# A change to a kernel

A Trainium2 kernel in Tile for eight cores. Each change is traced through the code before it is run; then its result is given, and at the end why.

## The inputs

From the reference program:

~~~python
kernel_name = 'mk_flamingo_gated_d2_seqx_r8_74ca0c'
~~~

The reference program's inputs, by name, type and shape, before any split over the cores:

~~~text
x: bfloat16 [128, 64, 128]
ctx_1024: bfloat16 [128, 64, 128]
g_xattn: bfloat16 [2]
g_ffn: bfloat16 [2]
L0_xattn_Wq: bfloat16 [128, 128]
L0_xattn_bq: bfloat16 [128]
L0_xattn_Wk: bfloat16 [128, 128]
L0_xattn_bk: bfloat16 [128]
L0_xattn_Wv: bfloat16 [128, 128]
L0_xattn_bv: bfloat16 [128]
L0_xattn_Wo: bfloat16 [128, 128]
L0_xattn_bo: bfloat16 [128]
L0_ffn_W1: bfloat16 [8, 128, 512]
L0_ffn_b1: bfloat16 [8, 512]
L0_ffn_W2: bfloat16 [8, 512, 128]
L0_ffn_b2: bfloat16 [8, 128]
L1_xattn_W_vk: bfloat16 [128, 128]
L1_xattn_b_vk: bfloat16 [128]
L1_xattn_W_lk: bfloat16 [128, 128]
L1_xattn_b_lk: bfloat16 [128]
L1_xattn_W_vv: bfloat16 [128, 128]
L1_xattn_b_vv: bfloat16 [128]
L1_xattn_W_lv: bfloat16 [128, 128]
L1_xattn_b_lv: bfloat16 [128]
L1_ffn_gate_w: bfloat16 [8, 128]
L1_ffn_gate_bias: bfloat16 [8]
L1_ffn_w1: bfloat16 [8, 128, 128]
L1_ffn_w3: bfloat16 [8, 128, 128]
L1_ffn_w2: bfloat16 [8, 128, 128]
L1_ffn_sw1: bfloat16 [256, 128]
L1_ffn_sw3: bfloat16 [256, 128]
L1_ffn_sw2: bfloat16 [128, 256]
~~~

## The kernel

This version passes the check below. Parts that the changes do not touch are left out, as marked.

~~~python
import re
import numpy as np
import concourse.tile as tile
from concourse import bass, mybir
from concourse.libnrt import PhysicalAddress, logical_to_physical_core_id
from concourse.kernels.custom_comms.operand import get_peer_info
from concourse.masks import make_identity
BF = mybir.dt.bfloat16
F16 = mybir.dt.float16
F32 = mybir.dt.float32
ACT = mybir.ActivationFunctionType
ALU = mybir.AluOpType
AX = mybir.AxisListType
ET = mybir.EngineType
NG = 4
T = 2
NE = 8
NX = NE + 2
NTH = 42
def input_shard_spec():
    s = (("core_a", "core_b", "hbm"), None, None)
    return {"x": s, "ctx_1024": s}
class Plan:
    def __init__(self, caps):
        self.ops, self.tiles, self.caps, self.acc = [], {}, caps, {}
    def tile(self, name, make, tag=None):
        self.tiles[name] = dict(make=make, tag=tag, users=[])
    def op(self, engs, fn, r=(), w=(), uses=(), lat=0.15, bias=0.0, key=None, table=None):
        if isinstance(engs, tuple):
            engs = [engs]
        o = dict(id=len(self.ops), engs=engs, fn=fn, deps={}, lat=lat, bias=bias, key=key, tiles=[], table=table, name=(list(w) + [""])[0])
        for n in r:
            a = self.acc.setdefault(n, ([], []))
            for p in a[0]:
                o["deps"][p["id"]] = p
        for n in w:
            a = self.acc.setdefault(n, ([], []))
            for p in a[0] + a[1]:
                o["deps"][p["id"]] = p
        for n in r:
            self.acc[n][1].append(o)
        for n in w:
            self.acc[n][0].append(o)
        for n in sorted(set(r) | set(w) | set(uses)):
            if n in self.tiles:
                o["tiles"].append(n)
                self.tiles[n]["users"].append(o)
        self.ops.append(o)
        return o
    def order(self):
        names = {"P": "PE", "A": "ACT", "V": "DVE", "G": "Pool", "S": "SP"}
        out = []
        for item in ORDER.split():
            i, e, where, fill = re.match(r"(\d+)([A-Z])([ca]?)(\d*)$", item).groups()
            o = self.ops[int(i)]
            o["eng"], o["where"], o["fill"] = names[e], where, int(fill or 0)
            assert o["eng"] in [e for e, _ in o["engs"]]
            out.append(o)
        assert len(out) == len(self.ops)
        return out
    def emit(self, order):
        env = {}
        for o in order:
            for n in o["tiles"]:
                if n not in env:
                    env[n] = self.tiles[n]["make"]()
                    if o["where"] == "" and "spare" in self.tiles[n]:
                        self.fill(self.tiles[n]["spare"](env[n]), o["fill"])
            if o["where"] == "c":
                self.fill(env["clk"][:], o["fill"])
            elif o["where"] == "a":
                self.fill(self.room, o["fill"], False)
            o["fn"](env, o["eng"])
    def fill(self, v, count, first=True):
        for _ in range(count):
            self.filler(v, first)
def kernel(tc, ins, outs):
    nc = tc.nc
    out = outs[0][:, :, :]
    ins = {k: v[(slice(None),) * len(v.shape)] for k, v in ins.items()}
    V, G, S_, PE = nc.vector, nc.gpsimd, nc.scalar, nc.tensor
    with (
        nc.allow_low_precision("16-bit operands, fp32 accumulation"),
        tc.sbuf_pool(name="const", bufs=1) as cp,
        tc.sbuf_pool(name="work", bufs=2) as wp,
        tc.psum_pool(name="ps", bufs=2) as pp,
        tc.tile_pool(name="scr", bufs=1, space=bass.MemoryType.DRAM) as dp,
    ):
        caps = {"mm": 2, "att": 2, "z": 3, "acc": 1,
                "P1": 3, "P2": 3, "MB": 2, "xe": 2, "Ym": 2, "GB": 2, "xgt": 2, "h": 6, "qkv": 4,
                "si": 3, "h3s": 2, "hh": 6, "hg": 3}
        plan = Plan(caps)
        cur = [None]
        def op(engs, fn, r=(), w=(), **k):
            o = plan.op(engs, fn, r, w, **k)
            o["group"] = cur[0]
            return o
        def wtile(shape, name, dt=BF):
            return cp.tile(shape, dt, name=name)
        def psum(name, tag, shape, dt=F32):
            n = 1
            for d in shape[1:]:
                n *= d
            n = n if dt == F32 else n // 2
            kept = {}
            def make():
                full = kept["full"] = pp.tile([128, 512], F32, name=tag, tag=tag, bufs=caps[tag])
                v = full[:, 0:n] if dt == F32 else full[:, 0:n].bitcast(dt)
                if len(shape) == 3:
                    v = v.rearrange("p (a b) -> p a b", a=shape[1])
                elif len(shape) == 4:
                    v = v.rearrange("p (a b c) -> p a b c", a=shape[1], b=shape[2])
                return v
            plan.tile(name, make, tag)
            plan.tiles[name]["spare"] = lambda v: kept["full"][:, 384:512]
        def sbuf(name, tag, shape, dt):
            bufs = caps.get(tag, NG)
            plan.tile(name, lambda: wp.tile(shape, dt, name=tag, tag=tag, bufs=bufs), tag if tag in caps else None)
        def mm(o, lhsT, rhs, start=True, stop=True):
            return PE.matmul(o, lhsT=lhsT, rhs=rhs, start=start, stop=stop, skip_group_check=True)
        def evac(o, i, e):
            if e == "ACT":
                S_.activation(o, i, ACT.Copy)
            else:
                V.tensor_copy(o, i)
        def dual(n, extra=0.0):
            return [("ACT", n * 0.833e-3 + 0.052 + extra), ("DVE", n * 1.042e-3 + 0.065)]
        def pe(cols):
            return ("PE", cols * 0.514e-3 + 0.004)
        def products(part, heads):
            return [("DVE", 0.065 + heads * 0.0667)] + ([("Pool", 0.05 + heads * 0.265)] if part else [])
        xr = ins["x"].flatten_outer_dims().rearrange("(n p) c -> p n c", p=128)
        cr = ins["ctx_1024"].flatten_outer_dims().rearrange("(n p) c -> p n c", p=128)
        xall = wtile([128, T * NG, 128], "xall")
        call = wtile([128, T * NG, 128], "call")
        nat = wtile([128, 8, 128], "nat")
        names = ["L0_xattn_Wq", "L0_xattn_Wk", "L0_xattn_Wv", "L0_xattn_Wo",
                 "L1_xattn_W_vk", "L1_xattn_W_lk", "L1_xattn_W_vv", "L1_xattn_W_lv"]
        bcol = wtile([128, 2], "bcol")
        wx = wtile([128, 3, 128], "wx", F16)
        brow = wtile([1, 4, 128], "brow")
        gts = wtile([128, 4], "gts")
        bob = wtile([128, 2, 128], "bob")
        for i in range(2):
            plan.tile(f"W1raw{i}", lambda: wp.tile([128, NE // 2, 512], BF, name="xgt", tag="xgt", bufs=caps["xgt"]), "xgt")
        for n, tag in (("w1", "GB"), ("w3", "GB"), ("w2", "Ym")):
            plan.tile(n, lambda tag=tag: wp.tile([128, NX, 128], BF, name=tag, tag=tag, bufs=caps[tag]), tag)
        W1 = wtile([128, NE, 512], "W1", F16)
        W2 = wtile([128, NE, 4, 128], "W2")
        b2p = wtile([128, T, 128], "b2p")
        gwn = wtile([128, 128], "gwn")
        gbias = wtile([128, NE], "gbias")
        ident = wtile([128, 128], "ident")
        id16 = wtile([128, 128], "id16", F16)
        sel = wtile([128, 16, 128], "sel", F16)
        mhalf = wtile([128, T], "mhalf", F32)
        A = wtile([128, 128], "A")
        ind = wtile([128, 128], "ind")
        neg = wtile([128, 128], "neg")
        thr = wtile([128, T, NTH], "thr", F32)
        Mpad = [wtile([128, 128], f"Mpad{g}", F16) for g in range(NG)]
        Gpad = [wtile([128, 128], f"Gpad{g}", F16) for g in range(NG)]
        land = nc.dram_tensor("land", [8, T * NG, 128, 128], BF)[:, :, :, :]
        tg = wtile([128, 4], "tg", F32)
        natc = wtile([128, 3, 128], "natc", F16)
        wkvT = wtile([128, 2, 128], "wkvT")
        woT = wtile([128, 128], "woT")
        Mf = wtile([128, 128], "Mf")
        wb = wtile([128, 1], "wb", F32)
        wvvT = wtile([128, 2, 128], "wvvT", F16)
        gwT = wtile([128, 128], "gwT")
        wT = {n: wtile([128, NX, 128], n) for n in ("w1T", "w3T", "w2T")}
        def const_ops():
            make_identity(nc, ident[:])
            G.tensor_copy(id16[:], ident[:])
            G.memset(mhalf[:], -0.5)
        BIG = 1.0e30
        HEADS = [(0, SPLIT), (SPLIT, 16)]
        loads = []
        issue = [0.0, 0.0]
        def dload(dst, src, name, kb, wide=True):
            i = issue[0]
            issue[0] = max(i, loads[-8] if len(loads) >= 8 else 0.0) + 0.38
            issue[1] = max(issue[0] + 0.65, issue[1]) + kb / (338.0 if wide else 180.0)
            loads.append(issue[1] + 0.95)
            o = op(("SP", issue[0] - i), lambda env, e: nc.sync.dma_start(out=dst(env) if callable(dst) else dst, in_=src),
                   w=[name], uses=[name[:2]], lat=loads[-1] - issue[0], key=-1000 + i)
            o["kind"] = ""
        op(("Pool", 0.9), lambda env, e: const_ops(), w=["ident", "id16"], key=-10)
        def fn(env, e):
            one = wp.tile([128, 1], F32, name="one")
            V.memset(one[:], 0.0)
            S_.activation(one[:], one[:], ACT.Exp)
        op(("ACT", 1.5), fn, w=["warm"], key=-10)
        clk = wtile([128, 128], "clk", F16)
        op(("DVE", 0.1), lambda env, e: V.memset(clk[:], 0.5), w=["clkw"], key=-900)["kind"] = ""
        psum("clk", "z", [128, 128])
        op(("PE", 3.0), lambda env, e: [mm(env["clk"][:], clk[:], clk[:]) for _ in range(28)], r=["clkw"], w=["clk"], key=-900)["kind"] = ""
        op(("DVE", 0.2), lambda env, e: V.memzero(wx[:]), w=["wx"], key=-10)
        op(("DVE", 0.3), lambda env, e: (V.memzero(b2p[:]), V.memzero(gwn[:])), w=["b2p0", "b2p1", "gwn"], key=-9)
        dload(xall[:, 0:T, :], xr[:, 0:T, :], "x0", 64, False)
        dload(nat[:, 0, :], ins[names[0]], "nat0", 32, False)
        dload(call[:, 0:T, :], cr[:, 0:T, :], "c0", 64, False)
        dload(nat[:, 1, :], ins[names[1]], "nat1", 32, False)
        for i, n in enumerate(["bq", "bk", "bv"]):
            dload(brow[:, i, :], ins["L0_xattn_" + n].unsqueeze(0), f"brow0{i}", 1)
        dload(nat[:, 2, :], ins[names[2]], "nat2", 32, False)
        dload(nat[:, 3, :], ins[names[3]], "nat3", 32, False)
        dload(xall[:, T:, :], xr[:, T:, :], "x1", 192, False)
        dload(call[:, T:, :], cr[:, T:, :], "c1", 192, False)
        dload(gts[:, 0:2], ins["g_xattn"].partition_broadcast(128), "gts0", 10)
        dload(gts[:, 2:4], ins["g_ffn"].partition_broadcast(128), "gts1", 10)
        dload(bob[:, 0, :], ins["L0_xattn_bo"].partition_broadcast(128), "bob0", 32, False)
        for i in range(2):
            dload(lambda env, i=i: env[f"W1raw{i}"][:], ins["L0_ffn_W1"][4 * i:4 * i + 4].rearrange("e c f -> c e f"), f"W1raw{i}", 512)
        for t in range(T):
            dload(b2p[t:2 * NE:2, t, :], ins["L0_ffn_b2"], f"b2p{t}", 2)
        for i in range(4, 8):
            dload(nat[:, i, :], ins[names[i]], f"nat{i}", 32, False)
        dload(bcol[:, 0:1], ins["L1_xattn_b_lk"].unsqueeze(1), "bcol0", 10)
        dload(bcol[:, 1:2], ins["L1_xattn_b_vk"].unsqueeze(1), "bcol1", 10)
        dload(brow[:, 3, :], ins["L1_xattn_b_vv"].unsqueeze(0), "brow3", 1)
        dload(bob[:, 1, :], ins["L1_xattn_b_lv"].partition_broadcast(128), "bob1", 32, False)
        dload(gwn[0:8, :], ins["L1_ffn_gate_w"], "gwn", 2)
        dload(gbias[:], ins["L1_ffn_gate_bias"].partition_broadcast(128), "gbias", 10)
        dload(W2[:], ins["L0_ffn_W2"].rearrange("e (k p) o -> p e k o", p=128), "W2", 1024, False)
        for n in ("w1", "w3"):
            dload(lambda env, n=n: env[n][:, 0:NE, :], ins["L1_ffn_" + n].rearrange("e i d -> i e d"), n, 256, False)
            dload(lambda env, n=n: env[n][:, NE:, :], ins["L1_ffn_s" + n].rearrange("(s i) d -> i s d", i=128), n + "s", 64, False)
        dload(lambda env: env["w2"][:, 0:NE, :], ins["L1_ffn_w2"].rearrange("e d i -> d e i"), "w2", 256, False)
        dload(lambda env: env["w2"][:, NE:, :], ins["L1_ffn_sw2"].rearrange("d (s i) -> d s i", i=128), "w2s", 64, False)
        def center(i, j, key):
            def fn(env, e):
                c0 = wp.tile([128, 1], F32, name="c0")
                V.tensor_copy(c0[:], nat[:, i, 0:1])
                V.tensor_scalar(natc[:, j, :], nat[:, i, :], c0[:], None, op0=ALU.subtract)
            op(("DVE", 0.4), fn, r=[f"nat{i}"], w=[f"natc{j}"], key=key)
        center(0, 0, -5)
        for nm_, lst in (("ptq", [0, 1]), ("ptv", [2, 3])):
            psum(nm_, "mm", [128, 4, 128], BF)
            def fn(env, e, nm_=nm_, lst=lst):
                for i in lst:
                    if i == 0:
                        PE.transpose(env[nm_][:, i % 2, :].bitcast(F16), natc[:, 0, :], id16[:])
                    else:
                        PE.transpose(env[nm_][:, i % 2, :], nat[:, i, :], ident[:])
            op(("PE", 0.22), fn, r=["natc0", "ident", "id16"] + [f"nat{i}" for i in lst], w=[nm_], key=-4)
        def fn(env, e):
            evac(wx[:, 0, :], env["ptq"][:, 0, :].bitcast(F16), e)
            evac(wkvT[:, 0, :], env["ptq"][:, 1, :], e)
        op([("DVE", 0.4), ("ACT", 0.33)], fn, r=["ptq"], w=["wx", "wkvT"], key=-4)
        def fn(env, e):
            V.tensor_copy(wx[0:1, 0:2, :], brow[:, 0:2, :])
            V.tensor_copy(wx[0:1, 2, :].rearrange("p (d e) -> p e d", d=8), brow[:, 2, :].rearrange("p (e d) -> p e d", d=8))
        op(("DVE", 0.3), fn, r=["brow00", "brow01", "brow02"], w=["wx"], key=-4)
        def fn(env, e):
            evac(wkvT[:, 1, :].rearrange("p (d e) -> p e d", d=8), env["ptv"][:, 0, :].rearrange("p (e d) -> p e d", d=8), e)
            evac(woT[:], env["ptv"][:, 1, :], e)
        op([("DVE", 0.4), ("ACT", 0.33)], fn, r=["ptv"], w=["wkvT", "woT"], key=-4)
        def fn(env, e):
            S_.activation(tg[:], gts[:], ACT.Tanh)
        op(("ACT", 0.1), fn, r=["gts0", "gts1"], w=["tg"], key=-1)
        def fn(env, e):
            V.tensor_scalar(tg[:, 2:3], tg[:, 2:3], 0.5, None, op0=ALU.mult)
            V.tensor_scalar(bob[:, 0, :], bob[:, 0, :], tg[:, 0:1], None, op0=ALU.mult)
        op(("DVE", 0.25), fn, r=["bob0"], w=["tg", "bob0"], key=-1)
        def fn(env, e):
            V.tensor_copy(A[:], ident[:])
            V.memset(A[0:1, :], -1.0)
            V.memset(A[0:1, 0:1], 0.0)
        op(("DVE", 0.35), fn, r=["ident"], w=["A"], key=0)
# ... lines 272 to 277 left out
        def fn(env, e):
            for j in range(NTH):
                k = j - 17
                v = float(k) if k >= 1 else float(np.nextafter(np.float32(k - 1), np.float32(1e9)))
                G.memset(thr[:, :, j:j + 1], v)
# ... lines 283 to 285 left out
        def fn(env, e):
            V.memzero(ind[:])
            V.memset(ind[0:1, 0:64], 1.0)
            V.memset(ind[32:33, 64:128], 1.0)
            V.memzero(neg[:])
            V.memset(neg[0:1, 64:128], -BIG)
            V.memset(neg[32:33, 0:64], -BIG)
# ... lines 293 to 299 left out
        def fn(env, e):
            pf = env["pf"]
            mm(pf[:, 0:128], nat[:, 5, :], natc[:, 1, :])
            mm(pf[:, 128:129], natc[:, 1, :], bcol[:, 0:1])
            mm(pf[:, 129:130], nat[:, 5, :], bcol[:, 1:2])
        op(("PE", 0.2), fn, r=["nat5", "natc1", "bcol0", "bcol1"], w=["pf"], key=16)
        def fn(env, e):
            pf = env["pf"]
            V.tensor_scalar(Mf[:], pf[:, 0:128], sc, None, op0=ALU.mult)
            V.tensor_scalar(Mf[:, 0:1], pf[:, 129:130], sc, None, op0=ALU.mult)
            V.tensor_scalar(wb[:], pf[:, 128:129], sc, None, op0=ALU.mult)
# ... lines 311 to 314 left out
        def fn(env, e):
            PE.transpose(env["ptx"][:, 0, :].bitcast(F16), natc[:, 2, :], id16[:])
            PE.transpose(env["ptx"][:, 1, :], nat[:, 7, :], ident[:])
        op(("PE", 0.15), fn, r=["natc2", "nat7", "ident", "id16"], w=["ptx"], key=17)
        def fn(env, e):
            V.tensor_copy(wvvT[:, 0, :], env["ptx"][:, 0, :].bitcast(F16))
            V.tensor_copy(wvvT[0:1, 0, :], brow[:, 3, :])
            V.tensor_copy(wvvT[:, 1, :], env["ptx"][:, 1, :])
# ... lines 323 to 329 left out
                def fn(env, e, a=a, b=b, pn=pn, sn=sn, cnt=cnt):
                    for j in range(a, b):
                        PE.transpose(env[pn][:, j - a, :], env[sn][:, j, :] if cnt > 1 else gwn[:], ident[:])
# ... lines 333 to 342 left out
            def stats(env, e):
                for t in range(T):
                    V.bn_stats(env[n + "st"][:, t, :], xin(env, t))
            op(("DVE", 0.41), stats, r=[xname], w=[n + "st"], lat=0.1)
            def aggr(env, e):
                for t in range(T):
                    V.bn_aggr(env[n + "mv"][:, t, :], env[n + "st"][:, t, :])
# ... lines 350 to 361 left out
                def norm(env, e, t=t):
                    rs, o, i = env[n + "rs"], env[n + "xn"][:, t, c:], xin(env, t)[:, c:]
                    if e == "ACT":
                        S_.activation(o, i, ACT.Identity, bias=rs[:, 1, t:t + 1], scale=rs[:, 0, t:t + 1])
                    else:
                        V.tensor_scalar(o, i, env[n + "mv"][:, t, 0:1], rs[:, 0, t:t + 1], op0=ALU.subtract, op1=ALU.mult)
                op([("ACT", 0.39), ("DVE", 0.25)], norm, r=[n + "rs", n + "rb", n + "mv", xname, n + "xn"], w=[f"{n}xn{t}"], bias=0.3)
        def flip(n, srcs, src, dst, tag, dt=F16, uses=()):
            psum(n + dst + "p", "mm", [128, T, 128], dt)
            sbuf(n + dst, tag, [128, T, 128], dt)
            def fn(env, e):
                for t in range(T):
                    PE.transpose(env[n + dst + "p"][:, t, :], src(env, t), (ident if dt == BF else id16)[:])
            op(pe(256), fn, r=srcs + ["ident", "id16"], w=[n + dst + "p"], uses=uses)
            op(dual(256), lambda env, e: evac(env[n + dst][:], env[n + dst + "p"][:], e), r=[n + dst + "p"], w=[n + dst])
        def attn0(g):
# ... lines 378 to 387 left out
            for t in range(T):
# ... lines 389 to 391 left out
                def fn(env, e, t=t, m=m):
                    pq = env[m + "pq"]
                    mm(pq[:], env[n + "xnT"][:, t, :], wx[:].rearrange("p a b -> p (a b)"), True, False)
                    mm(pq[:, 128:384], env[f"g{g}_ctxT"][:, t, :], wkvT[:].rearrange("p a b -> p (a b)"), False, True)
                op(pe(640), fn, r=[n + "xnT", f"g{g}_ctxT", "wx", "wkvT"], w=[m + "pq"], uses=["clk"] if g == 0 else [])
                op(dual(384), lambda env, e, m=m: evac(env[m + "qkv"][:], env[m + "pq"][:], e), r=[m + "pq"], w=[m + "qkv"])
                sbuf(m + "P1", "P1", [128, 256, 8], F16)
                for part, (a, b) in enumerate(HEADS):
                    def fn(env, e, m=m, a=a, b=b):
                        qkv = env[m + "qkv"]
                        q = qkv[:, 8 * a:8 * b].rearrange("p (h d) -> p h d", d=8).unsqueeze(2).to_broadcast([128, b - a, 16, 8])
                        k = qkv[:, 128:256].rearrange("p (e d) -> p e d", d=8).unsqueeze(1).to_broadcast([128, b - a, 16, 8])
                        (V if e == "DVE" else G).tensor_tensor(
                            env[m + "P1"][:, 16 * a:16 * b, :].rearrange("p (h e) d -> p h e d", e=16), q, k, op=ALU.mult)
# ... lines 406 to 411 left out
                        def fn(env, e, m=m, a=a, b=b):
                            P1 = env[m + "P1"][:, 16 * a:16 * b]
                            (V if e == "DVE" else G).tensor_tensor(P1[:, :, 0:4], P1[:, :, 0:4], P1[:, :, 4:8], op=ALU.add)
                        op([("DVE", 0.335), ("Pool", 1.1)], fn, r=[m + "P10"] + ([m + "P11"] if part else []),
                           w=[f"{m}P4{part}"], uses=[m + "P1"])
                def fn(env, e, m=m, n_=n_):
                    for d in range(n_):
                        mm(env[m + "S"][:], id16[:], env[m + "P1"][:, :, d], d == 0, d == n_ - 1)
# ... lines 420 to 424 left out
                op(pe(256), lambda env, e, m=m: mm(env[m + "S"][:].rearrange("p (h e) -> p h e", e=16), ident[:],
                                                  env[m + "nmx"][:].unsqueeze(2).to_broadcast([128, 16, 16]), False, True),
                   r=[m + "nmx"], w=[m + "S"])
                sbuf(m + "P2", "P2", [128, 16, 9, 16], F16)
# ... lines 429 to 432 left out
                    def fn(env, e, m=m, a=a, b=b):
                        P2 = env[m + "P2"][:, a:b]
                        w_ = P2[:, :, 8, :].unsqueeze(2).to_broadcast([128, b - a, 8, 16])
                        v = env[m + "qkv"][:, 256:384].rearrange("p (d e) -> p d e", e=16).unsqueeze(1).to_broadcast([128, b - a, 8, 16])
                        (V if e == "DVE" else G).tensor_tensor(P2[:, :, 0:8, :], w_, v, op=ALU.mult)
# ... lines 438 to 442 left out
                        def fn(env, e, m=m, a=a, b=b):
                            P2 = env[m + "P2"][:, a:b]
                            (V if e == "DVE" else G).tensor_tensor(P2[:, :, :, 0:8], P2[:, :, :, 0:8], P2[:, :, :, 8:16], op=ALU.add)
                        op([("DVE", 0.365), ("Pool", 1.25)], fn, r=[m + "P20"] + ([m + "P21"] if part else []),
                           w=[f"{m}P3{part}"], uses=[m + "P2"])
                def fn(env, e, m=m, pre=pre):
                    n_ = 8 if pre else 16
                    for k in range(n_):
                        mm(env[m + "AV"][:], id16[:], env[m + "P2"][:, :, :, k], k == 0, k == n_ - 1)
# ... lines 452 to 461 left out
            def fn(env, e):
                for t in range(T):
                    mm(env[n + "po"][:, t, :], env[n + "cxT"][:, t, :], woT[:], t == 0, t == T - 1)
# ... lines 465 to 469 left out
        def bcast_rows(n, pad, padname, tag, g, fast):
# ... lines 471 to 476 left out
            plan.tile(n + "scr", lambda: dp.tile([16, 128], F16, name=f"{tag}scr{g}"))
# ... lines 478 to 484 left out
        def bcast_pair(n, name, ks, tag):
            psum(name, tag, [128, len(ks), T, 128])
            def fn(env, e):
                for i, k in enumerate(ks):
                    for t in range(T):
                        mm(env[name][:, i, t, :], sel[:, 2 * k + t, :], env[n + "T"][:], i == 0 and t == 0, i == len(ks) - 1 and t == T - 1)
            op(pe(512), fn, r=[n + "T", "sel"], w=[name])
        def ffn0(g):
# ... lines 493 to 498 left out
            def fn(env, e):
                s = env[n + "s"]
                V.tensor_tensor(s[:], env[x1][:, :, 0], env[x1][:, :, 1], op=ALU.add)
                V.scalar_tensor_tensor(s[:], env[n + "mv"][:, :, 0], -2.0, s[:], op0=ALU.mult, op1=ALU.add)
            op(("DVE", 0.27), fn, r=[x1, n + "mv"], w=[n + "s"])
            def fn(env, e):
                s = env[n + "s"]
                V.tensor_tensor(s[:], s[:], env[n + "rs"][:, 0, :], op=ALU.mult)
            op(("DVE", 0.08), fn, r=[n + "rs"], w=[n + "s"])
            def fn(env, e):
                s, ge = env[n + "s"], env[n + "ge"]
                V.tensor_tensor(ge[:], s[:].unsqueeze(2).to_broadcast([128, T, NTH]), thr[:], op=ALU.is_ge)
            op(("DVE", 0.16), fn, r=[n + "s", "thr"], w=[n + "ge"])
            def fn(env, e):
                ge = env[n + "ge"]
                V.tensor_tensor(ge[:, :, 0:NTH - 2], ge[:, :, 0:NTH - 2], ge[:, :, 2:NTH], op=ALU.subtract)
            op(("DVE", 0.16), fn, w=[n + "ge"])
            def fn(env, e):
                V.tensor_reduce(Mpad[g][:, 0:16].rearrange("p (e t) -> p t e", t=T),
                                env[n + "ge"][:, :, 0:NTH - 2].rearrange("p t (j e) -> p t e j", e=NE), axis=AX.X, op=ALU.add)
# ... lines 519 to 524 left out
            for par in range(2):
# ... lines 526 to 541 left out
                    def fn(env, e, par=par, c2=c2, q=q):
                        for c in range(2):
                            f = (c2 * 2 + c) * 128
                            for k in range(par, NE, 2):
                                mm(env[f"{q}z{c2}"][:, c], W1[:, k, f:f + 128], env[n + "xe"][:, k], k < 2, k >= 6)
                    op(pe(2048), fn, r=[q + "xe0", q + "xe4"] + [f"W1_{k}" for k in range(NE)], w=[f"{q}z{c2}"], uses=[n + "xe", q + "h0", q + "h1"])
                    def fn(env, e, c2=c2, q=q):
                        h, z = env[f"{q}h{c2}"], env[f"{q}z{c2}"]
                        if e == "ACT":
                            S_.activation(h[:], z[:], ACT.Relu)
                        else:
                            V.tensor_scalar(h[:], z[:], 0.0, None, op0=ALU.max)
                    op(dual(512), fn, r=[f"{q}z{c2}"], w=[f"{q}h{c2}"], bias=0.2)
                for t in range(T):
                    psum(f"{q}Y{t}", "z", [128, 4, 128])
                    def fn(env, e, par=par, t=t, q=q):
                        for k in range(4):
                            mm(env[f"{q}Y{t}"][:], env[f"{q}h{k // 2}"][:, k % 2, t, :], W2[:, par::2, k, :], k == 0, k == 3)
                    op(pe(2048), fn, r=[q + "h0", q + "h1", "W2"], w=[f"{q}Y{t}"])
                    def fn(env, e, par=par, t=t, q=q):
                        Y, Ym = env[f"{q}Y{t}"], env[n + "Ym"]
                        if e == "DVE":
                            msk = Mpad[g][:, par * T + t:2 * NE:2 * T]
                            V.tensor_tensor(Ym[:, t, par], Y[:], msk.unsqueeze(2).to_broadcast([128, 4, 128]), op=ALU.mult)
                        else:
                            for k in range(4):
                                e2 = (2 * k + par) * T + t
                                S_.activation(Ym[:, t, par, k, :], Y[:, k, :], ACT.Copy, scale=env[n + "M32"][:, e2:e2 + 1])
                    op([("DVE", 0.6), ("ACT", 1.0)], fn, r=[f"{q}Y{t}", f"Mpad{g}", n + "M32"], w=[f"{q}Ym{t}"], uses=[n + "Ym"])
            psum(n + "acc", "mm", [128, T, 128])
            lv = LEVELS[g]
            names_ = [f"{n}{p}Ym{t}" for p in range(2) for t in range(T)]
# ... lines 574 to 586 left out
            def fn(env, e):
                acc = env[n + "acc"]
                for t in range(T):
                    mm(acc[:, t, :], env[n + "T"][:], b2p[:, t, :], t == 0, False)
                for par, k in terms:
                    mm(acc[:], id16[:], env[n + "Ym"][:, :, par, k, :], False, (par, k) == terms[-1])
            op(pe(256 * (1 + len(terms))), fn, r=names_ + [n + "T", "b2p0", "b2p1", "id16"], w=[n + "acc"], uses=[n + "Ym"])
            sbuf(f"x2_{g}", "x2", [128, T, 128], F32)
            op(("DVE", 0.4), lambda env, e: V.scalar_tensor_tensor(env[f"x2_{g}"][:], env[n + "acc"][:], tg[:, 2:3], env[x1][:],
                                                                op0=ALU.mult, op1=ALU.add),
               r=[n + "acc", x1, "tg"], w=[f"x2_{g}"])
        def xattn1(g):
            n = f"c{g}_"
# ... lines 600 to 603 left out
            def fn(env, e):
                if e == "ACT":
                    S_.activation(env[n + "kf"][:], env[n + "pk"][:], ACT.Identity, bias=wb[:])
                else:
                    V.tensor_scalar(env[n + "kf"][:], env[n + "pk"][:], wb[:], None, op0=ALU.add)
# ... lines 609 to 616 left out
            def fn(env, e):
                S = env[n + "S"]
                for t in range(T):
                    mm(S[:, t, :], ind[:], neg[:], t == 0, False)
                    mm(S[:, t, :], env[n + "xnT"][:, t, :], env[n + "kf"][:, t, :], False, True)
            op(pe(512), fn, r=[n + "xnT", n + "kf", "ind", "neg"], w=[n + "S"])
            sbuf(n + "nm", "nm", [128, 4, T], F32)
# ... lines 624 to 626 left out
            def fn(env, e):
                nm = env[n + "nm"]
                for t in range(T):
                    S_.activation(env[n + "ex"][:, t, :], env[n + "S"][:, t, :], ACT.Exp, bias=nm[:, 0, t:t + 1],
                                  accum_out=nm[:, 1, t:t + 1])
# ... lines 632 to 637 left out
            def fn(env, e):
                for t in range(T):
                    mm(env[n + "pv"][:, t, :], env[n + "xnT"][:, t, :], wvvT[:, 0, :], t == 0, t == T - 1)
            op(pe(256), fn, r=[n + "xnT", "wvvT", n + "nm"], w=[n + "pv"])
            for t in range(T):
                def fn(env, e, t=t):
                    ri = env[n + "nm"][:, 2, t:t + 1]
                    if e == "ACT":
                        S_.activation(env[n + "vv"][:, t, :], env[n + "pv"][:, t, :], ACT.Copy, scale=ri)
                    else:
                        V.tensor_scalar(env[n + "vv"][:, t, :], env[n + "pv"][:, t, :], ri, None, op0=ALU.mult)
# ... lines 649 to 651 left out
            def fn(env, e):
                pn = env[n + "pn"]
                for t in range(T):
                    mm(pn[:, t, :], env[ctxT][:, t, :], wvvT[:, 1, :], t == 0, False)
                    mm(pn[:, t, :], env[n + "ex"][:, t, :], env[n + "vv"][:, t, :], False, t == T - 1)
            op(pe(512), fn, r=[ctxT, n + "ex", n + "vv0", n + "vv1", "wvvT"], w=[n + "pn"], uses=[n + "vv"])
            op(dual(256), lambda env, e: evac(env[n + "vp"][:], env[n + "pn"][:], e), r=[n + "pn"], w=[n + "vp"])
            flip(n, [n + "ex"], lambda env, t: env[n + "ex"][:, t, :], "exT", "exT")
            psum(n + "po", "att", [128, T, 128])
            def fn(env, e):
                for t in range(T):
                    mm(env[n + "po"][:, t, :], env[n + "exT"][:, t, :], env[n + "vp"][:, t, :], t == 0, t == T - 1)
            op(pe(256), fn, r=[n + "exT", n + "vp"], w=[n + "po"])
            sbuf(f"x3_{g}", "x3", [128, T, 128], F32)
            def fn(env, e):
                for t in range(T):
                    V.scalar_tensor_tensor(env[f"x3_{g}"][:, t, :], env[n + "po"][:, t, :], env[n + "nm"][:, 3, t:t + 1],
                                           env[n + "xb"][:, t, :], op0=ALU.mult, op1=ALU.add)
            op(("DVE", 0.53), fn, r=[n + "po", n + "xb", n + "rg"], w=[f"x3_{g}"], uses=[n + "nm"])
        def router(g):
            n = f"d{g}_"
            x3 = f"x3_{g}"
            layernorm(n, lambda env, t: env[x3][:, t, :], x3, None, "d", feat0=False)
            flip(n, [n + "xn0", n + "xn1"], lambda env, t: env[n + "xn"][:, t, :], "xnT", "xnTd", uses=[n + "xn"])
            psum(n + "pl", "mm", [128, T, NE])
            sbuf(n + "mx", "gmx", [128, 3, T], F32)
            sbuf(n + "ex", "gex", [128, T, NE], F32)
            sbuf(n + "sb", "gsb", [128, T, 2 * NE], F32)
            def fn(env, e):
                for t in range(T):
                    mm(env[n + "pl"][:, t, :], env[n + "xnT"][:, t, :], gwT[:, 0:NE], t == 0, t == T - 1)
            op(("PE", 0.06), fn, r=[n + "xnT", "gwT0"], w=[n + "pl"])
            op(("DVE", 0.1), lambda env, e: V.tensor_reduce(env[n + "mx"][:, 0, :], env[n + "pl"][:], axis=AX.X, op=ALU.max),
               r=[n + "pl"], w=[n + "mx"])
            op(("DVE", 0.09), lambda env, e: V.tensor_tensor(
                env[n + "ex"][:], env[n + "pl"][:], env[n + "mx"][:, 0, :].unsqueeze(2).to_broadcast([128, T, NE]), op=ALU.subtract),
               r=[n + "pl", n + "mx"], w=[n + "u"], uses=[n + "ex"])
            op(("ACT", 0.1), lambda env, e: S_.activation(env[n + "ex"][:], env[n + "ex"][:], ACT.Tanh, scale=0.5),
               r=[n + "u"], w=[n + "th"], uses=[n + "ex"])
            def fn(env, e):
                ex, sb, mx = env[n + "ex"], env[n + "sb"], env[n + "mx"]
                V.tensor_scalar(sb[:, :, 0:NE], ex[:], -1.0, 1.0, op0=ALU.mult, op1=ALU.add)
                V.reciprocal(sb[:, :, 0:NE], sb[:, :, 0:NE])
                V.scalar_tensor_tensor(ex[:], ex[:], 1.0, sb[:, :, 0:NE], op0=ALU.add, op1=ALU.mult)
                V.tensor_reduce(mx[:, 1, :], ex[:], axis=AX.X, op=ALU.add)
            op(("DVE", 0.78), fn, r=[n + "th", n + "mx"], w=[n + "ex"], uses=[n + "sb"])
            def fn(env, e):
                mx, ex, sb = env[n + "mx"], env[n + "ex"], env[n + "sb"]
                for t in range(T):
                    V.scalar_tensor_tensor(sb[:, t, 0:NE], gbias[:], mx[:, 1, t:t + 1], ex[:, t, :], op0=ALU.mult, op1=ALU.add)
                V.reciprocal(mx[:, 2, :], mx[:, 1, :])
            op(("DVE", 0.36), fn, r=[n + "ex", "gbias"], w=[n + "mx", n + "sb"])
            def fn(env, e):
                sb = env[n + "sb"]
                for t in range(T):
                    V.max(sb[:, t, NE:], sb[:, t, 0:NE])
            op(("DVE", 0.16), fn, w=[n + "sb"])
            def fn(env, e):
                ex, sb = env[n + "ex"], env[n + "sb"]
                for t in range(T):
                    V.scalar_tensor_tensor(sb[:, t, 0:NE], sb[:, t, 0:NE], sb[:, t, NE + 1:NE + 2], ex[:, t, :],
                                           op0=ALU.is_ge, op1=ALU.mult)
            op(("DVE", 0.16), fn, r=[n + "ex"], w=[n + "sb"])
            op(("DVE", 0.09), lambda env, e: V.tensor_tensor(
                Gpad[g][:, 0:16].rearrange("p (e t) -> p t e", t=T), env[n + "sb"][:, :, 0:NE],
                env[n + "mx"][:, 2, :].unsqueeze(2).to_broadcast([128, T, NE]), op=ALU.mult),
               r=[n + "sb", n + "mx"], w=[f"Gpad{g}"])
            bcast_rows(n, Gpad[g], f"Gpad{g}", "GB", g, g in FASTG)
        def accumulators():
            full = pp.tile([128, 2, T, 128], F32, name="acc", tag="acc", bufs=caps["acc"])
            plan.room = full[:, 1, 0, :]
            return full[:, 0]
        def ffn1(g):
            n, x3 = f"d{g}_", f"x3_{g}"
            plan.tiles[n + "acc"] = dict(make=lambda: accumulators(), tag="acc", users=[], spare=lambda v: plan.room)
            order = list(range(NE, NX, 2)) + list(range(0, NE, 2))
            for e_ in order:
                q = f"{n}{e_}"
                wn = [f"{w}{4 * (e_ // 4)}" for w in ("w1T", "w3T")]
                psum(q + "h1", "z", [128, 2, T, 128])
                psum(q + "h3", H3TAG, [128, 2, T, 128])
                def fn(env, e, e_=e_, q=q):
                    for c in range(2):
                        mm(env[q + "h1"][:, c], wT["w1T"][:, e_ + c, :], env[n + "xnT"][:])
                    for c in range(2):
                        mm(env[q + "h3"][:, c], wT["w3T"][:, e_ + c, :],
                           env[n + "xnT"][:])
                op(pe(1024), fn, r=[n + "xnT"] + wn, w=[q + "h1", q + "h3"])
                sbuf(q + "si", "si", [128, 2, T, 128], BF)
                sbuf(q + "hh", "hh", [128, 2, T, 128], BF)
                op(("ACT", 0.48), lambda env, e, q=q: S_.activation(env[q + "si"][:], env[q + "h1"][:], ACT.Silu),
                   r=[q + "h1"], w=[q + "si"], table="silu")
                if (g, e_) in HHACT:
                    sbuf(q + "h3s", "h3s", [128, 2, T, 128], BF)
                    op(("ACT", 0.48), lambda env, e, q=q: S_.activation(env[q + "h3s"][:], env[q + "h3"][:], ACT.Copy),
                       r=[q + "h3"], w=[q + "h3s"])
                    op([("DVE", 0.335), ("Pool", 1.1)], lambda env, e, q=q: (V if e == "DVE" else G).tensor_tensor(
                        env[q + "hh"][:], env[q + "si"][:], env[q + "h3s"][:], op=ALU.mult), r=[q + "si", q + "h3s"], w=[q + "hh"])
                else:
                    op(("DVE", 0.6), lambda env, e, q=q: V.tensor_tensor(env[q + "hh"][:], env[q + "si"][:], env[q + "h3"][:], op=ALU.mult),
                       r=[q + "si", q + "h3"], w=[q + "hh"])
                last = q + "hh"
                if e_ < NE:
                    last = q + "hg"
                    sbuf(last, "hg", [128, 2, T, 128], BF)
                    if g in FASTG:
                        bcast_pair(n, q + "gb", [e_, e_ + 1], GBTAG)
                        op(("DVE", 0.6), lambda env, e, q=q: V.tensor_tensor(env[q + "hg"][:], env[q + "hh"][:], env[q + "gb"][:], op=ALU.mult),
                           r=[q + "hh", q + "gb"], w=[last])
                    else:
                        op([("DVE", 0.335), ("Pool", 1.1)], lambda env, e, q=q, e_=e_: (V if e == "DVE" else G).tensor_tensor(
                            env[q + "hg"][:], env[q + "hh"][:], env[n + "B"][:, e_:e_ + 2], op=ALU.mult), r=[q + "hh", n + "B"], w=[last])
                def fn(env, e, e_=e_, last=last):
                    for c in range(2):
                        for t in range(T):
                            mm(env[n + "acc"][:, t, :], env[last][:, c, t, :], wT["w2T"][:, e_ + c, :],
                               e_ == order[0] and c == 0 and t == 0, e_ == order[-1] and c == 1 and t == T - 1)
                op(pe(512), fn, r=[last, f"w2T{4 * (e_ // 4)}"], w=[n + "acc"])
            plan.tile(f"fo{g}", lambda: cp.tile([128, T, 128], BF, name=f"fo{g}"))
            op(("DVE", 0.4), lambda env, e: V.scalar_tensor_tensor(env[f"fo{g}"][:], env[n + "acc"][:], tg[:, 3:4], env[x3][:],
                                                                op0=ALU.mult, op1=ALU.add),
               r=[n + "acc", x3, "tg"], w=[f"fo{g}"])
            op(("SP", 0.4), lambda env, e: nc.sync.dma_start(out=orr[:, 0, T * g:T * g + T, :], in_=env[f"fo{g}"][:]),
               r=[f"fo{g}"], w=[f"own{g}"])
            op(("Pool", 1.5), lambda env, e: send(g, env[f"fo{g}"]), r=[f"fo{g}"], w=["remote"], lat=2.5)
            op(("Pool", 3.0), lambda env, e: receive(g), w=["remote"])
        rows = out.flatten_outer_dims().rearrange("(r n p) c -> r n p c", r=8, p=128)
        orr = out.flatten_outer_dims().rearrange("(r n p) c -> p r n c", r=8, p=128)
        def send(g, fo):
            for arm in tc.SwitchCoreId([ET.Pool]):
                r = arm.logical % 8
                root = arm.logical - r
                if r == 0:
                    if g == 0:
                        cc.wait_entry_barrier(synchronizes=[land])
                else:
                    dst = PhysicalAddress.from_phys(logical_to_physical_core_id(root, arm.node_id_4, trn_type="TRN2"))
                    info = get_peer_info(arm.pa, dst)
                    cc.remote_dma(land[r, T * g:T * g + T].rearrange("n p c -> p n c"), fo[:], remote_sem=cc.sems[g],
                                  pid=info.peer_pid, routing_id=info.peer_routing_id, dma_engine_mask=info.peer_dma_mask)
        def receive(g):
            last = g == NG - 1
            for arm in tc.SwitchCoreId([ET.Pool, ET.SP] if last else [ET.Pool]):
                r = arm.logical % 8
                root = arm.logical - r
                if r == 0:
                    total = 0
                    for k in range(1, 8):
                        src = PhysicalAddress.from_phys(logical_to_physical_core_id(root + k, arm.node_id_4, trn_type="TRN2"))
                        total += bin(get_peer_info(src, arm.pa).peer_dma_mask).count("1")
                    cc.wait_inc(cc.sems[g], total, acquire=[land[:, T * g:T * g + T]])
                    (nc.sync if last else G).dma_start(out=rows[1:8, T * g:T * g + T], in_=land[1:8, T * g:T * g + T])
        for g in range(NG):
            cur[0] = g
            for stage in (attn0, ffn0, xattn1, router, ffn1):
                stage(g)
        cur[0] = None
        plan.filler = lambda v, first=True: mm(v, clk[:], clk[:], first, True)
        order = plan.order()
        with tc.collective(replica_groups=[list(range(8))], shared_outs=[land], sems=NG) as cc:
            with tc.manual_schedule(engines={ET.PE, ET.Activation, ET.DVE, ET.Pool, ET.SP}):
                plan.emit(order)
SPLIT = 12
FASTM = ()
PRE = (2, 3)
SPRE = ()
LEVELS = (2, 2, 2, 2)
HHACT = [(0, 0), (0, 4), (0, 8), (1, 0), (1, 4), (1, 8), (2, 0), (2, 4), (2, 8), (3, 0), (3, 4), (3, 8)]
FASTG = (2, 3)
MBTAG = "z"
GBTAG = "att"
H3TAG = "att"
SELKEY = 4
ORDER = """
    0G 1A 2V 6S 5V 3P 7S 70V 8S 4V 67G 49V 9S 10S 11S 12S 99V 13S 41V 314G 14S 104G 100V 107P 271G 42P 15S 101V
    611G 108V 102G 44A 16S 17S 45V 360G 18S 69G 103V 106A 19S 105A 43Pc23 193G 20S 658G 46A 531G 21S 109Pc1 71G
    110A 22S 112Pc6 23S 433V 125P 24S 266V 113A 126A 434V 115V 614P 47A 114V 441P 615A 25S 442A 274P 26S 275A 128V
    27S 116P 267V 28S 435V 127V 29S 52P 48V 56P 53A 147G 268V 129P 606V 618G 57A 117V 269G 607V 30S 72V 118P 58P
    31S 130V 119A 68G 62P 32S 59A 608V 270V 60P 120V 33S 131P 272A 111G 54P 34S 61A 74P 273V 35S 436G 75V 132A
    276P 36S 64P 63A 121V 134G 697P 37S 133V 277A 122P 38S 65A 39S 55A 437V 704G 76V 40S 73V 278G 698A 279P 123V
    50P 438G 280A 124V 77P 609G 135P 439A 78V 440A 282G 281V 51A 79P 292P 80A 136V 66G 610V 443P 293A 137V 283P
    444A 445G 295V 613A 294V 612A 485G 446P 138P 447A 284V 296P 139A 448V 449G 140P 524P 297V 285P 525A 141V 298P
    286A 353P 142V 299A 83P 354A 450P 288V 301G 84A 300V 85P 461P 143V 86A 451V 302P 144G 462A 150V 145G 287V 464G
    452P 89P 146V 151V 453A 303V 616P 149A 152V 289P 463V 617A 455G 90A 153V 148A 454V 97P 619P 98A 620A 160P 154V
    456G 457V 161A 156P 290V 157A 634P 304V 291V 158S 95P 621V 635A 465P 155G 96A 622G 636V 305P 186P 458P 306A
    637G 466V 187A 307P 159S 467P 459V 91P 308V 468A 92A 460V 470G 638P 469V 309V 81P 472G 623P 639V 82A 310V 471V
    311V 317V 640P 93P 312G 624V 641A 87P 162V 94A 625P 171G 473P 88A 318V 643V 163P 626A 319V 474V 320V 475V 321V
    628V 476P 323P 164A 165P 627V 322G 324A 477A 325S 313V 642V 172P 315A 166A 629V 645G 316A 478P 167P 173V 644V
    326S 479V 327P 174P 168V 480V 646P 328V 175A 481V 169P 630V 482G 647V 483G 488V 648V 176P 170A 484V 489V 329V
    338G 178P 487A 490V 491V 486A 492V 177A 332P 493G 179A 180G 494P 631P 498P 333A 341P 632V 181V 182G 499A 633V
    495A 183G 496S 649P 339P 342A 650A 651P 184P 340A 652V 330P 185V 497S 653V 196G 188V 345P 331A 654V 189V 655V
    661V 656G 190V 334P 346A 191G 657V 662V 659V 336P 663V 660A 192V 664V 195A 665V 194V 335A 666G 671P 500V 509G
    197P 343P 672V 198A 337V 199P 344A 501P 200V 348G 201A 347V 667P 512P 668A 202V 502A 349G 669S 203V 209P 204P
    513A 350G 510P 210V 205V 206V 207P 511A 351P 208A 503P 670S 352V 355V 363G 211P 514P 504A 356V 212V 357G 358G
    213V 507P 515A 214V 359V 215G 362V 216G 505P 361A 673V 508A 682G 217V 364P 676P 506V 219V 218V 516P 365V 677A
    518G 366P 517A 683P 367V 520G 368A 519G 371P 220P 685P 221A 369V 684A 370V 372V 373A 521V 222P 246P 686A 223V
    224V 376P 225A 522P 247A 377V 235P 226V 689P 523V 227V 534G 237A 374P 526V 687P 690A 228V 375V 229V 527V 230V
    378P 248V 236A 528G 231P 674P 529G 232A 379V 233S 238G 688V 251P 675A 530V 380V 240P 253A 533V 680P 252A 381V
    382V 242A 383G 254V 234S 241A 678P 681V 532A 243G 384V 692V 386A 535P 257P 385V 536A 679V 694G 387P 537P 258A
    239P 691G 538V 388A 259V 539A 542Pa1 389P 390V 244V 255G 418Pa2 391V 693V 245P 260V 695P 249G 696V 392A 420A
    402Pa1 540V 393V 544A 547P 707G 407P 419A 543V 250P 541V 394V 545P 256P 699V 261P 395V 700V 408A 396V 701G
    262V 548A 702G 397V 546V 409A 263S 398P 421V 264G 399A 703V 549P 403A 410V 400S 706V 705A 550V 404A 708P8 413P
    551V 709A 405G 552V 710P 414A 553V 711V 401S 554G 415V 406P5 712A 715P 424P 555V 556V 265G 557V 558Pa1 559V
    425A 713V 560Pa5 589P 714V 561V 716V 562V 720P 411V 416V 590A 412Pa5 426V 422G 563A 417P 717A 721A 564V 718P
    591A 571P 719A 427V 592G 423P 573A 565V 722P 428P 723V 572A 576P 429V 583P 578A 574V 430S 431G 724V 577A 575P
    566V 596P 725V 584A 567V 579V 597A 568V 585V 726G 569Pa3 727G 570A 598V 580Pa3 728V 581V 586P 730A 729A 587V
    593Pa2 582P 594V 432G 731P 599P 732A 588P 600V 769P 733P 595P 770A 734V 744P 735V 736A 771V 601P 745A 602V
    746A 762P 737V 603S 604G 749P 764A 747V 763A 756P 738V 750A 765V 748P 757A 739V 740V 751A 741V 758V 742Pa8
    743A 752V 753Pa2 759P 754V 605G 760V 766Pa5 755P 767V 772P 761P 773V 768P 774P 775V 776S 777G 778G
"""
~~~

## The check

Each version is built for the chip and then run in the instruction-level simulator with its race detector on. The run must end, and the outputs must be finite and agree with the reference within bounds. A version can fail by a data race, a semaphore race, a deadlock, NaN or inf, wrong values, a read of memory that it has not written, or a refusal by the build. The simulator fills memory that was never written with NaN and refuses most reads of bytes that still belong to an earlier tile. Tile gives a tile its slot at its first write; tiles of one tag take their slots in the order in which the code first writes them, while other ready work may be reordered; a deadlock over slots is found when the kernel is built.

## Change 1, to the kernel above

~~~diff
--- before.py
+++ after.py
@@ -51,7 +51,7 @@
         names = {"P": "PE", "A": "ACT", "V": "DVE", "G": "Pool", "S": "SP"}
         out = []
         for item in ORDER.split():
-            i, e, where, fill = re.match(r"(\d+)([A-Z])([ca]?)(\d*)$", item).groups()
+            i, e, where, fill = re.match(r"(\d+)([A-Z])([cab]?)(\d*)$", item).groups()
             o = self.ops[int(i)]
             o["eng"], o["where"], o["fill"] = names[e], where, int(fill or 0)
             assert o["eng"] in [e for e, _ in o["engs"]]
@@ -68,6 +68,10 @@
                         self.fill(self.tiles[n]["spare"](env[n]), o["fill"])
             if o["where"] == "c":
                 self.fill(env["clk"][:], o["fill"])
+            elif o["where"] == "b":
+                new = next(n for n in self.tiles if n.endswith("acc") and n[0] == "d" and n not in env)
+                env[new] = self.tiles[new]["make"]()
+                self.fill(self.room, o["fill"])
             elif o["where"] == "a":
                 self.fill(self.room, o["fill"], False)
             o["fn"](env, o["eng"])
@@ -850,12 +854,12 @@
     382V 242A 383G 254V 234S 241A 678P 681V 532A 243G 384V 692V 386A 535P 257P 385V 536A 679V 694G 387P 537P 258A
     239P 691G 538V 388A 259V 539A 542Pa1 389P 390V 244V 255G 418Pa2 391V 693V 245P 260V 695P 249G 696V 392A 420A
     402Pa1 540V 393V 544A 547P 707G 407P 419A 543V 250P 541V 394V 545P 256P 699V 261P 395V 700V 408A 396V 701G
-    262V 548A 702G 397V 546V 409A 263S 398P 421V 264G 399A 703V 549P 403A 410V 400S 706V 705A 550V 404A 708P8 413P
-    551V 709A 405G 552V 710P 414A 553V 711V 401S 554G 415V 406P5 712A 715P 424P 555V 556V 265G 557V 558Pa1 559V
-    425A 713V 560Pa5 589P 714V 561V 716V 562V 720P 411V 416V 590A 412Pa5 426V 422G 563A 417P 717A 721A 564V 718P
-    591A 571P 719A 427V 592G 423P 573A 565V 722P 428P 723V 572A 576P 429V 583P 578A 574V 430S 431G 724V 577A 575P
-    566V 596P 725V 584A 567V 579V 597A 568V 585V 726G 569Pa3 727G 570A 598V 580Pa3 728V 581V 586P 730A 729A 587V
-    593Pa2 582P 594V 432G 731P 599P 732A 588P 600V 769P 733P 595P 770A 734V 744P 735V 736A 771V 601P 745A 602V
-    746A 762P 737V 603S 604G 749P 764A 747V 763A 756P 738V 750A 765V 748P 757A 739V 740V 751A 741V 758V 742Pa8
-    743A 752V 753Pa2 759P 754V 605G 760V 766Pa5 755P 767V 772P 761P 773V 768P 774P 775V 776S 777G 778G
+    262V 548A 702G 397V 546V 409A 263S 398P 421V 264G 399A 703V 549Pb2 403A 410V 400S 706V 705A 550V 404A 708P8
+    413P 551V 709A 405G 552V 710P 414A 553V 711V 401S 554G 415V 406P5 712A 715P 424P 555V 556V 265G 557V 558Pa1
+    559V 425A 713V 560Pa5 589P 714V 561V 716V 562V 720P 411V 416V 590A 412Pa5 426V 422G 563A 417P 717A 721A 564V
+    718P 591A 571P 719A 427V 592G 423P 573A 565V 722P 428P 723V 572A 576P 429V 583P 578A 574V 430S 431G 724V 577A
+    575P 566V 596P 725V 584A 567V 579V 597A 568V 585V 726G 569Pa3 727G 570A 598V 580Pa3 728V 581V 586P 730A 729A
+    587V 593Pa2 582P 594V 432G 731P 599P 732A 588P 600V 769P 733P 595P 770A 734V 744P 735V 736A 771V 601P 745A
+    602V 746A 762P 737V 603S 604G 749P 764A 747V 763A 756P 738V 750A 765V 748P 757A 739V 740V 751A 741V 758V
+    742Pa8 743A 752V 753Pa2 759P 754V 605G 760V 766Pa5 755P 767V 772P 761P 773V 768P 774P 775V 776S 777G 778G
 """
~~~

### Trace

1. The hunks in order:
   - `Plan.order`: the token pattern accepts a third letter, `([cab]?)`, so `where` may be "b".
   - `Plan.emit`: a new branch for "b" picks a tile name, calls its `make`, stores it in `env`, then runs `self.fill(self.room, o["fill"])` ahead of the op. It touches PSUM tag "acc" (bufs 1) and `plan.room`.
   - `ORDER`: `549P` becomes `549Pb2`, and the lines after it are rewrapped. `406P5` keeps its text.

2. Parsing. `549Pb2` gives i=549, e="P", where="b", fill=2. Does the rewrap lose or swap a token? The old line after 549 reads 403A 410V 400S 706V 705A 550V 404A 708P8 413P, and the new text gives the same sequence with the break before 413P. The later breaks move one to three tokens down: 559V, then 718P, 575P, 587V, 602V and 742Pa8 start lines. The tail still ends 776S 777G 778G. `assert len(out) == len(self.ops)` sees the same count.

3. Numbering the ops around the change. The last op is 778, `receive(3)`. Tokens 263S 264G 265G, 430S 431G 432G, 603S 604G 605G and 776S 777G 778G are own, send and receive of groups 0 to 3. Group 1 ffn1 counts 5+6+5+6+5 = 27 ops for e_ = 8, 0, 2, 4, 6 (HHACT adds one at 8, 0 and 4), plus 4 for fo, own, send and receive, making 31. It therefore runs from 402 to 432: 402 is the h1/h3 matmul of e_=8 and 406 its accumulate, the first user of `d1_acc`. 429 is `fo1`. For group 0 the last accumulate is 261 and `fo0` is 262. Group 2 ffn1 has 5+7+6+7+6+4 = 35 ops, from 571. Op 549 is a PE op before that, in the xattn1/router part of group 2. Parts of xattn1 and layernorm are left out, but 549P followed by 550V fits `po` and the `x3` update.

4. Which name does `next(...)` return at 549? The filter wants names ending "acc", starting with "d" and not in `env`. Such names are inserted only by `plan.tiles[n + "acc"]` in ffn1 with n = `d{g}_`, in group order: d0_acc, d1_acc, d2_acc, d3_acc. The ffn0 accumulator is `n + "acc"` too, but if its prefix began with "d" it would collide with the ffn1 entry; the line defining that prefix is left out. The router fixes `d{g}_` as its own, and attention tiles use other names. `d0_acc` entered `env` at its first accumulate, before 261P, and 406 stands after 549. The result is `d1_acc`, the tile that 406 would have made next.

5. Does `self.room` point to the new tile at the fill? `make` is `lambda: accumulators()`, which runs `plan.room = full[:, 1, 0, :]` and returns `full[:, 0]`. `plan` is the same object as `self`, so the fill uses the new room. The tile is [128, 2, 2, 128] fp32: 512 columns, 2 KiB, one bank. acc is columns 0-255 and room is columns 256-383.

6. Is the old accumulator finished when the new tile claims the only slot? The first write of the new tile is now a filler on PE at 549. The accessors of d0's tile are its accumulates up to 261P, the fillers with "a" on the old room (among them 542Pa1, 418Pa2, 402Pa1) and the reader 262V. The order has `261P 395V 700V 408A 396V 701G 262V 548A ... 703V 549Pb2`. All of them come before 549, so the slot's release waits on 262V and the filler waits on that release. The Trainium skill's PSUM page says that a PE write and a VectorE read in one bank and quadrant collide even at different columns; the release on 262V keeps the two apart.

7. Can that wait close a cycle? PE at 549 waits for DVE op 262. Op 262 needs 261P, `x3_0`, `tg` and the fresh `fo0`, a const tile of its own name. Everything ahead of 262V on DVE is listed earlier than 262V and hence before 549P, and the dependencies of a listed op point back in the list. PE has issued all its own earlier ops, 398P included. Had the slot been claimed before 262V in the list, DVE would have needed a release that could not come; here the order is the other way. `po` was made in the tile loop just before, under "att", a different tag, so first-write order inside "acc" stays d0, d1, d2, d3. No cycle.

8. What happens to 406P5? Its tile loop finds `d1_acc` in `env`, so neither `make` nor the spare fill runs, and the five fillers there vanish. `where` is "", so no other branch fires. Does 406 rely on those fillers? Its first matmul has `e_ == order[0] and c == 0 and t == 0`, so start is True. No: the five wrote only room.

9. Accumulation bits. The two fillers use `first=True`, start and stop both True, on room columns. The Trainium skill's PSUM page says that a first_mm clears the bits of the whole bank, not the data. At 549 no partial sum lives in the new tile. At 406 the first matmul (t=0) clears the bank again and overwrites columns 0-127; t=1 has start False, finds clear bits in columns 128-255 and overwrites; c=1 then adds. The sequence 406, 412, 417, 423, 428 uses no later start, so the sums hold.

10. Do later fillers hit the sums? After 549 the next "a" is 558Pa1, after 406P5 in the list. It uses `first=False` on the d1 room, which clears nothing. 560Pa5 and 412Pa5 are alike. Between 549 and 406 there is 708P8, whose fill goes to the spare of its own newly made tile, with start True in that tile's bank, not the acc bank. Two live tiles never share a bank here, as each takes a whole one.

11. Later accumulators. `d2_acc` and `d3_acc` are still made at their own first ops, since no other "b" occurs. The first accumulate of group 2 is 575P, listed after 429V, the reader of `d1_acc`. `plan.room` moves to d2 then, with no stale use left: the "a" tokens on d2's room (569, 580, 593) follow 575P.

12. Operands of the added matmuls: `mm(v, clk[:], clk[:])` with clk a [128,128] F16 SBUF tile written at the start by `V.memset(clk[:], 0.5)`, and v a [128,128] fp32 PSUM view of 512 bytes in one bank. That is legal on PE. Room is never read, and acc is read only by 429V after 428P, with all 256 columns written.

13. Weighing. The riskiest new access is the filler's early write into the single acc slot at 549; `262V`, which stands before `549Pb2`, closes it, through the release of d0's tile. The start flag in 406 restores the bits whatever the fillers left. The remaining doubt is the unseen prefix of ffn0, which the router's own use of `d{g}_` makes unlikely to matter. The forecast is a pass.

Verdict before the run: it passes the check (chance of passing: 95 in 100).

### Result

The version passed the check.

## Why change 1 passed

A near version read memory that it had not written, or went out of bounds:

~~~text
concourse.bass_interp.WorkerFailure: Worker process crashed during simulation: 1 (exit code 1), 2 (exit code 1), 3 (exit code 1), 4 (exit code 1), 5 (exit code 1), 6 (exit code 1), 7 (exit code 1), 8 (exit code 1)
Worker 1 raised RuntimeError: Attempt to read data for psum tensor acc_2342 (id: 153) accessed memory that's potentially conflicting with
- acc_1689 (line 725, id: 139)
~~~

From that version to this one:

~~~diff
--- before.py
+++ after.py
@@ -72,5 +72,5 @@
                 new = next(n for n in self.tiles if n.endswith("acc") and n[0] == "d" and n not in env)
                 env[new] = self.tiles[new]["make"]()
-                self.fill(self.room, o["fill"], False)
+                self.fill(self.room, o["fill"])
             elif o["where"] == "a":
                 self.fill(self.room, o["fill"], False)
~~~

The fragile place is the first touch of `d1_acc`, now made by the two fillers at `549Pb2` and no longer by 406. The tile takes the only "acc" slot after 262V has read `d0_acc`. In columns 256 to 383 the earlier fillers at 542, 418 and 402 wrote with `first=False`, after the start matmul of 239 had cleared the bits there, and they left them set.

The line that keeps it right is `self.fill(self.room, o["fill"])`: its default `first=True` makes each filler a start matmul, which clears the bank's bits and overwrites, so nothing old is read. The near version passed `False` there. A matmul without the start flag adds where the bit is set, and adding reads. Its message, a read of `acc_2342` conflicting with `acc_1689`, fits that: likely the first filler at 549 met bytes still belonging to `d0_acc`, though no op is named.

The deciding rule, add on a set bit and clear by `first_mm`, is the Trainium skill's PSUM page; the refusal of old-tile bytes is the checker's.

The "a" branch passes `False` too. It is protected because the tile's own start matmul (239, 406) clears the bits first. Before the change, 406P5 also opened its tile with start-flag spare fills.

On a chip. No chip run of this version is shown, and a pass in the simulator leaves that open.

The trace in hindsight. The forecast was right. Step 9 decided it by noting `first=True` on room, but it did not ask what a filler without the flag would read; the near run answers that. Step 12 is false: "Room is never read"; with `first=False` all five fillers of 560Pa5 add onto room, whose bits 558Pa1 had set, and adding reads it. Step 7 is false in "DVE would have needed a release": 262V writes fresh `fo0`; PE, claiming the slot, is what waits. Step 3 took 549 as `po` and step 4 the ffn0 prefix by guess, on left-out lines; the pass settles that the pick at 549 built and ran. Step 2 is false in "one to three tokens": each line break after 549 moves by exactly one token. The other counts hold.

To carry over. When a filler or other dummy matmul becomes the first write of a reused PSUM slot, check that it carries the start flag: without it, bits left by the previous tile turn the write into a read of that tile's data.
